# A change to a kernel

A Trainium2 kernel in raw Bass. Each change is traced through the code before it is run; then its result is given, and at the end why.

## The inputs

From the reference program:

~~~python
kernel_name = 'mk_conv_seq_d2_conv_nchw512_101b3e'
~~~

The reference program's inputs, by name, type and shape:

~~~text
x: float32 [8, 512, 32, 32]
L0_conv_gn_w: float32 [512]
L0_conv_gn_b: float32 [512]
L0_conv_qkv_w: float32 [1536, 512]
L0_conv_qkv_b: float32 [1536]
L0_conv_proj_w: float32 [512, 512]
L0_conv_proj_b: float32 [512]
L1_conv_wq: float32 [512, 512]
L1_conv_wk: float32 [512, 512]
L1_conv_wv: float32 [512, 512]
L1_conv_wo: float32 [512, 512]
L1_conv_ln_w: float32 [512]
L1_conv_ln_b: float32 [512]
~~~

## The kernel

This version passes the check below. Parts that the changes do not touch are left out, as marked.

~~~python
from contextlib import ExitStack
from dataclasses import dataclass
import numpy as np
import concourse.bass as bass
from concourse import mybir
ALU = mybir.AluOpType
ACT = mybir.ActivationFunctionType
F32 = mybir.dt.float32
F32R = mybir.dt.float32r
AX_X = mybir.AxisListType.X
P = 128
HALF = 512
BATCH, C, N = 8, 512, 1024
CT = C // P
NT = N // P
HEADS, HD = 8, 64
PAIRS = HEADS // 2
GROUP = C // 32
GN_EPS = 1e-5
ATT_SCALE = HD ** -0.5
class Count:
    def __init__(self, keys, step=1):
        self.value = {k: (n + 1) * step for n, k in enumerate(keys)}
        assert len(self.value) == len(keys)
    def __call__(self, key):
        return self.value[key]
ALL_HEADS, ALL_PAIRS = BATCH * HEADS, BATCH * PAIRS
STEPS = NT
TILES = ALL_HEADS * STEPS
# ... lines 30 to 50 stand in the diff
        if kind == 0 and g > 0:
            o = [("o", b0 - 1, t, i) for t in range(CT) for i in range(2)]
            for s in range(7):
                put(b, 1 + s, o[s])
            put(a + 2, 0, o[7])
# ... lines 56 to 74 stand in the diff
    return "vqko".index(piece[0]) * PAIRS + piece[-1] % PAIRS
PIECES = list(dict.fromkeys(piece_of(u) for u in UNIT_ORDER if u[0] in "vkqo" and u[0] != "vt"))
W_SLOTS = 2
FRESH = [m for m, piece in enumerate(PIECES) if piece_index(piece) not in map(piece_index, PIECES[:m])]
EARLY = 5
V_ORDER = [u for u in UNIT_ORDER if u[0] == "v"]
V_BEFORE = {u: w[1:] for w, u in zip(V_ORDER, V_ORDER[1:])}
def last_unit(piece):
    return (*piece, 1)
AHEAD = 3
def max_tile(h, s):
    if s < AHEAD:
        return h, NT - AHEAD + s
    return (h + 1, s - AHEAD) if h + 1 < ALL_HEADS else None
def before(h, s):
    return (h, s - 1) if s else (h - 1, STEPS - 1)
BANKS = 3
READ_BEHIND = dict(m=12, k=18, q=18, v=12, vt=18, o=14, g=10)
FREE_STEPS = {(h, s) for h in range(ALL_HEADS) for s in range(STEPS) if max_tile(h, s) and (h, s) not in PARTS}
POOL_PAIR = (1, 2)
def bank_events():
    at, begin, end = 0, {}, {}
    def take(e, columns):
        nonlocal at
        begin.setdefault(e, at)
        at += columns
        end[e] = at
    for u in PROLOGUE:
        take(u, 12)
    for h in range(ALL_HEADS):
        for s in range(STEPS):
            at += 6
            if (h, s) in FREE_STEPS:
                take(("m", *max_tile(h, s)), 2)
            else:
                at += 2
            for u, parts in PARTS.get((h, s), []):
                take(u, {"g": 1, "vt": 2}.get(u[0], 12 * len(parts) // len(UNIT_PARTS)))
            at += 4
    for u in EPILOGUE:
        take(u, 12)
    return begin, end
def assign_banks():
    begin, end = bank_events()
    lives = [[] for _ in range(BANKS)]
    for e in begin:
        if e[0] == "m":
            for i in POOL_PAIR:
                lives[i].append(e)
    def read(e):
# ... lines 125 to 130 stand in the diff
    for e in begin:
        if e[0] != "m":
            near = [[w for w in lives[i] if abs(begin[w] - begin[e]) < 100] for i in range(BANKS)]
            i = min(range(BANKS), key=lambda i: (sum(clash(e, w) for w in near[i]), i not in POOL_PAIR,
                                                 max([read(w) for w in near[i] if begin[w] < begin[e]], default=0)))
            bank[e] = i
            lives[i].append(e)
    for e in begin:
        where = POOL_PAIR if e[0] == "m" else (bank[e],)
        had[e] = [max((w for w in lives[i] if begin[w] < begin[e]), key=begin.get, default=None) for i in where]
    return bank, had
BANK, HAD_BANK = assign_banks()
def q_slot(h):
    return h % 3
def k_slot(h):
    return h % 4
@dataclass
class FirstLayer:
    ctx: ExitStack
    programs: dict
    shared: dict
    signals: dict
FIRST = []
def attention_layer(nc, x, w_pieces, bias_half, bias_v, bias_o, gn_wb, x1, consts):
    ident, gmat, s_const = consts
    ctx, places = ExitStack(), ExitStack()
    def sb(name, shape, dt=F32):
        return places.enter_context(nc.sbuf_tensor(name, shape, dt))
    def sem(name):
        return ctx.enter_context(nc.semaphore(name))
    wh = sb("w_high", [P, W_SLOTS, CT * P], F32R)
    wl = sb("w_low", [P, W_SLOTS, CT * P], F32R)
    xs = sb("x_tiles", [P, CT, N])
    hh = sb("h_high", [P, CT, N], F32R)
    hl = sb("h_low", [P, CT, N], F32R)
    k1 = sb("k_high_low", [P, 4, N], F32R)
    k2 = sb("k_high_one", [P, 4, N], F32R)
    q1 = sb("q_high_high", [P, 3, N], F32R)
    q2 = sb("q_low_max", [P, 3, N], F32R)
    v1 = sb("v_high", [P, 2, NT, 3, HD], F32R)
    v2 = sb("v_low", [P, 2, NT, 3, HD], F32R)
    ph = sb("p_high", [P, 2, N], F32R)
    pl = sb("p_low", [P, 2, N], F32R)
    p_full = sb("p_full", [P, 2, N])
    nd = sb("num_den", [P, 2, N])
    on = sb("o_normed", [P, N])
    oh = sb("o_high", [P, PAIRS, N], F32R)
    ol = sb("o_low", [P, PAIRS, N], F32R)
    v32 = sb("v_full", [P, HALF])
    sb("spare_small", [P, 2, 2, NT])
    mtop = sb("row_max_top", [P, 2, NT], F32R)
    bh = sb("bias_qk", [HD, 3 * HEADS])
    par = sb("columns", [P, 4, CT])
    bv, bo, gn_w, gn_b = (par[:, i, :] for i in range(4))
    bst = sb("bn_parts", [P, 2, 6])
    mv = sb("mean_var", [P, CT, 2])
    carry = sb("carry", [P, 1])
    gs = sb("gn_small", [P, 9, CT])
    dcol = sb("den_columns", [P, 2, NT])
    rcol = sb("rec_columns", [P, 2, NT])
    rrow = nc.dram_tensor("rec_rows", [2, N], F32).ap()
    w_split = nc.dram_tensor("w_split", [4 * PAIRS, 2, P, CT * P], F32).ap()
    tiles = ctx.enter_context(nc.psum_tensor("tiles", [P, 4, N], F32))
    ring, pv = tiles[:, 0:2, :], tiles[:, 2, HALF:N]
    banks = [tiles[:, 2, 0:HALF], tiles[:, 3, 0:HALF], tiles[:, 3, HALF:N]]
    raw2 = xs[:, :, :].rearrange("p c n -> p (c n)").rearrange("p (w m o) -> p w m o", w=2, m=CT)
    wv_p, wo_p = (t[:, :, :].rearrange("p c n -> p (c n)").rearrange("p (a m o) -> p a m o", a=2, m=CT)
                  for t in (hh, hl))
    s_unit, s_sc, s_max, s_phu, s_plu = (sem(n) for n in ("s_unit", "s_sc", "s_max", "s_phu", "s_plu"))
    s_ph, s_p32, s_kqh, s_v32, s_vh, s_nd, s_oh, s_hh, s_rawh = (
        sem(n) for n in ("s_ph", "s_p32", "s_kqh", "s_v32", "s_vh", "s_nd", "s_oh", "s_hh", "s_rawh"))
    s_mrow = [sem(f"s_mrow{i}") for i in range(2)]
# ... lines 203 to 209 stand in the diff
    s_raw2, s_raw2h, s_raw2l = sem("s_prod_raw"), sem("s_prod_high"), sem("s_prod_low")
    s_w = [sem(f"s_w{i}") for i in range(W_SLOTS)]
    s_twin = {(kind, i): sem(f"s_twin_{kind}{i}") for kind in "kq" for i in range(2)}
    s_dcol, s_rrow, s_rb = ([sem(f"{n}{a}") for a in range(2)] for n in ("s_dcol", "s_rrow", "s_rb"))
    s_xin = [sem(f"s_xin{i}") for i in range(CT)]
    s_xout = [sem(f"s_xout{i}") for i in range(CT)]
    s_par = sem("s_par")
    unit = Count(UNIT_ORDER)
    kq = Count([u for u in UNIT_ORDER if u[0] in ("k", "q")])
    vv = Count([u for u in UNIT_ORDER if u[0] == "v"])
    vt = Count([u for u in UNIT_ORDER if u[0] == "vt"])
    oo = Count([u for u in UNIT_ORDER if u[0] == "o"])
    bn2 = Count([(b, t, i) for b in range(BATCH) for t in range(CT) for i in range(2)])
    bt = Count([(b, t) for b in range(BATCH) for t in range(CT)])
    gst = Count([(b, w) for b in range(BATCH) for w in ("dev", "mean", "sq", "esum", "var", "ws", "bs")])
    in_turn = []
    for b in range(BATCH):
        in_turn += ([("r", b - 2)] if b > 1 else []) + [("x", b)]
    xin = Count(in_turn + [("r", BATCH - 2), ("r", BATCH - 1)], 16)
    xout = Count(list(range(BATCH)), 16)
    def fill_of(u):
        return banks[BANK[u]]
    def maxima(h, i):
        return h * NT + i + 1
    def max_place(h, s):
        return tiles[:, 3, :] if (h, s) in FREE_STEPS else ring[:, (h * STEPS + s + 1) % 2, :]
    h32 = Count([(0, 0)] + [(b, t) for b in range(1, BATCH) for t in range(CT)])
    def place(w):
        if w < W_SLOTS:
            return on[:, w * HALF:(w + 1) * HALF], wh[:, w, :], wl[:, w, :]
        if w < EARLY:
            a, cols = (w - W_SLOTS) // 2, slice((w % 2) * HALF, (w % 2 + 1) * HALF)
            return nd[:, a, cols], ph[:, a, cols], pl[:, a, cols]
        i = (w - EARLY) % 2
        return (xs[:, 2 * i, 0:HALF], xs[:, 2 * i, HALF:N].bitcast(F32R), xs[:, 2 * i + 1, 0:HALF].bitcast(F32R))
    def place_use(w):
        return (w, 1) if w < EARLY else (EARLY + (w - EARLY) % 2, (w - EARLY) // 2 + 1)
    def tensor(pe, then):
        mm = nc.tensor.matmul
        def fill_free(u):
            for w in HAD_BANK[u]:
                if w is not None:
                    bank_read(w)
        def bank_read(w):
            if w[0] == "m":
                pe.wait_ge(s_mx, maxima(*w[1:]))
            elif w[0] == "g":
                pe.wait_ge(s_gst, gst((w[1], "mean" if w[2] == 0 else "var")))
            elif w[0] == "v":
                pe.wait_ge(s_v32, vv(w))
            elif w[0] == "vt":
                pe.wait_ge(s_vl, vt(w))
            elif w[0] == "o":
                pe.wait_ge(s_x1, oo(w))
# ... lines 264 to 269 stand in the diff
            slot = m % W_SLOTS
            high, low = (oh, ol) if u[0] == "o" else (hh, hl)
            if 0 in parts:
                if m < W_SLOTS:
                    pe.wait_ge(s_rawh, m + 1)
                    pe.wait_ge(s_rawl, m + 1)
                else:
                    pe.wait_ge(s_w[slot], 32 * (m // W_SLOTS))
                if u[0] == "o":
                    pe.wait_ge(s_ol, PAIRS * (u[1] + 1))
# ... lines 280 to 286 stand in the diff
                w1, w2 = wh[:, slot, c * P:(c + 1) * P], wl[:, slot, c * P:(c + 1) * P]
# ... lines 288 to 294 stand in the diff
            fill_free(u)
            pe.wait_ge(s_v32, vv(("v", u[1], u[2])))
            for j in range(NT // 2):
                last = nc.tensor.transpose(fill[:, j * P:(j + 1) * P], v32[:, j * P:(j + 1) * P], ident[:, :])
            last.then_inc(s_unit, 1)
        def group_sums(u):
            fill = fill_of(u)
            fill_free(u)
            if u[2] == 0:
                pe.wait_ge(s_mv, bt((u[1], CT - 1)))
                src = mv[:, :, 0]
            else:
                pe.wait_ge(s_gst, gst((u[1], "esum")))
                src = gs[:, 3, :]
            mm(fill[:, 0:CT], gmat[:, :], src, start=True, stop=True).then_inc(s_unit, 1)
        def unit_work(u, parts=UNIT_PARTS):
            if u[0] == "g":
                group_sums(u)
            elif u[0] == "vt":
                turn_v(u)
            else:
                project(u, parts)
        def max_products(h, i, out):
            first = (i // 4) * HALF + i % 4
            for n in range(2):
                last = mm(out[:, n * HALF:(n + 1) * HALF], q1[:, q_slot(h), first:first + HALF - 3:4],
                          k1[:, k_slot(h), n * HALF:(n + 1) * HALF], start=True, stop=True)
            last.then_inc(s_max, 1)
        def take_first_max(i):
            if i % 4 == 0:
                pe.wait_ge(s_kqh, kq(("q", 0, i // 4)))
                pe.wait_ge(s_twin["q", i // 4], 32)
                pe.wait_ge(s_kql, kq(("k", 0, 1)))
            if i > 1:
                pe.wait_ge(s_mx, i - 1)
            max_products(0, i, ring[:, i % 2, :])
        def take_max(h, i, at):
            g = h // 2
            if h % 2 == 0 and i == 0:
                pe.wait_ge(s_kql, kq(("k", g, 1)))
            if h % 2 == 0 and i % 4 == 0:
                pe.wait_ge(s_kqh, kq(("q", g, i // 4)))
                pe.wait_ge(s_twin["q", i // 4], 32 * (g + 1))
            t = at[0] * STEPS + at[1]
            if at in FREE_STEPS:
                fill_free(("m", h, i))
            elif t > 0:
# ... lines 342 to 344 left out
            max_products(h, i, max_place(*at))
        def scores(h, s):
            t, wk, wq = h * STEPS + s, k_slot(h), q_slot(h)
# ... lines 348 to 361 left out
            for n in range(2):
                mm(out[:, n * HALF:(n + 1) * HALF], k1[:, wk, keys[n]], q1[:, wq, queries], start=True, stop=False)
            if s % 4 == 0:
                pe.wait_ge(s_mrow[s // 4], 16 * (h + 1))
            for n in range(2):
                last = mm(out[:, n * HALF:(n + 1) * HALF], k2[0:HD + 1, wk, keys[n]], q2[0:HD + 1, wq, queries],
                          start=False, stop=True)
            last.then_inc(s_sc, 1)
        def weights_of(v, t, n):
            h, j = t // STEPS, 2 * (t % 4) + n
            return v[:, (h // 2) % 2, j, h % 2:h % 2 + 2, :].rearrange("p a d -> p (a d)")
        def weigh_high(t):
            if t % 4 == 0 and t > 0:
                pe.wait_ge(s_nd, t // 4)
            if t % (2 * STEPS) == 0:
                pe.wait_ge(s_vl, vt(("vt", t // (2 * STEPS), 1)))
            pe.wait_ge(s_ph, t + 1)
            for n in range(2):
                p = ph[:, t % 2, n * HALF:(n + 1) * HALF]
                mm(pv[:, :], weights_of(v1, t, n), p, start=(t % 4 == 0 and n == 0), stop=False)
                last = mm(pv[:, :], weights_of(v2, t, n), p, start=False, stop=False)
            last.then_inc(s_phu, 1)
        def weigh_low(t):
            pe.wait_ge(s_pl, t + 1)
            for n in range(2):
                last = mm(pv[:, :], weights_of(v1, t, n), pl[:, t % 2, n * HALF:(n + 1) * HALF],
                          start=False, stop=(t % 4 == 3 and n == 1))
            last.then_inc(s_plu, 1)
        def step(h, s):
            t = h * STEPS + s
# ... lines 392 to 397 left out
            for u, parts in PARTS.get((h, s), []):
                unit_work(u, parts)
# ... lines 400 to 410 left out
        for h in range(ALL_HEADS):
            for s in range(STEPS):
                step(h, s)
# ... lines 414 to 416 left out
        def last_output(t, out):
# ... lines 418 to 420 left out
            pe.wait_ge(s_ol, ALL_PAIRS)
            pe.wait_ge(s_oh, ALL_PAIRS)
            for i in range(2):
                cols = slice(i * HALF, (i + 1) * HALF)
                for c in range(CT):
# ... lines 426 to 428 left out
                    last = mm(out[:, cols], w2, oh[:, c, cols], start=False, stop=(c == CT - 1))
                last.then_inc(s_unit, 1)
        then(pe, last_output)
    def scalar(act, then):
# ... lines 433 to 441 left out
            act.wait_ge(s_sc, t + 1)
            if t > 1:
                act.wait_ge(s_phu, t - 1)
            nc.scalar.activation(ph[:, r, :], ring[:, r, :], ACT.Exp, scale=ATT_SCALE).then_inc(s_ph, 1)
            if t > 1:
                act.wait_ge(s_pl, t - 1)
            nc.scalar.activation(p_full[:, r, :], ring[:, r, :], ACT.Exp, scale=ATT_SCALE).then_inc(s_p32, 1)
        def product_high(n):
            to, m = (wv_p, wo_p)[n // CT], n % CT
            if n == 0:
                act.wait_ge(s_unit, unit(last_unit(("v", ALL_PAIRS - 1))))
            act.wait_ge(s_raw2, 16 * (n // CT + 1))
            nc.scalar.activation(to[:, 0, m, :], raw2[:, n // CT, m, :], ACT.Copy).then_inc(s_raw2h, 1)
        def numer_denom(t):
            h, i = t // STEPS, (t % STEPS) // 4
            act.wait_ge(s_plu, t + 1)
            if i == 0 and h > 1:
                act.wait_ge(s_on, h - 1)
            nc.scalar.activation(nd[:, h % 2, i * HALF:(i + 1) * HALF], pv[:, :], ACT.Copy).then_inc(s_nd, 1)
        def kq_high(u):
            kind, n, i = u
            fill = fill_of(u)
            act.wait_ge(s_unit, unit(u))
            cols = slice(i * HALF, (i + 1) * HALF)
            for a in range(2):
                h = 2 * n + a
                if kind == "q" and h > 2:
                    act.wait_ge(s_sc, (h - 3) * STEPS + 4 * (i + 1))
                bias = (HEADS if kind == "k" else 0) + h % HEADS
                to = q1[0:HD, q_slot(h), cols] if kind == "q" else k1[0:HD, k_slot(h), cols]
                last = nc.scalar.activation(to, fill[a * HD:(a + 1) * HD, :], ACT.Identity,
                                            bias=bh[:, bias:bias + 1])
            last.then_inc(s_kqh, 1)
        def v_full(u):
            p = u[1] % PAIRS
            act.wait_ge(s_unit, unit(u))
            if vv(u) > 1:
                act.wait_ge(s_unit, unit(("vt", *V_BEFORE[u])))
            nc.scalar.activation(v32[:, :], fill_of(u)[:, :], ACT.Identity, bias=bv[:, p:p + 1]).then_inc(s_v32, 1)
        def v_high(u):
            n, i = u[1], u[2]
            act.wait_ge(s_unit, unit(u))
            nc.scalar.activation(v1[:, n % 2, 4 * i:4 * i + 4, 0:3:2, :],
                                 fill_of(u)[:, :].rearrange("p (j a d) -> p j a d", j=4, a=2),
                                 ACT.Copy).then_inc(s_vh, 1)
        def normed_full(b, t):
            act.wait_ge(s_gab, b + 1)
# ... lines 489 to 495 stand in the diff
            else:
                act.wait_ge(s_h32, h32((b, t)))
            nc.scalar.activation(hh[:, t, :], xs[:, t, :], ACT.Copy).then_inc(s_hh, 1)
        def o_high(g):
            act.wait_ge(s_on, 2 * g + 2)
            nc.scalar.activation(oh[:, g % PAIRS, :], on[:, :], ACT.Copy).then_inc(s_oh, 1)
        def unit_high(u):
            if u[0] in ("k", "q"):
                kq_high(u)
            elif u[0] == "v":
                v_full(u)
            elif u[0] == "vt":
                v_high(u)
        def step(h, s):
            t = h * STEPS + s
# ... lines 511 to 525 stand in the diff
                split_high(t + EARLY)
            if h == ALL_HEADS - 2:
                product_high(s)
        for w in range(EARLY):
            split_high(w)
        act.wait_ge(s_par, 16 * 4)
        normed_full(0, 0)
        for t in range(CT):
            normed_high(0, t)
        for u in PROLOGUE:
            unit_high(u)
        for w in range(W_SLOTS, EARLY):
            act.wait_ge(s_split[w], 32)
        for h in range(ALL_HEADS):
            for s in range(STEPS):
                step(h, s)
        numer_denom(TILES - 1)
        then(act, lambda: o_high(ALL_PAIRS - 1))
    def vector(dve, then):
        stt, tt = nc.vector.scalar_tensor_tensor, nc.vector.tensor_tensor
        def split_low(w):
            raw, high, low = place(w)
            dve.wait_ge(s_rawh, w + 1)
            tt(low, raw, high.bitcast(F32), ALU.subtract).then_inc(s_rawl, 1)
        def reduce_first_max(i):
            dve.wait_ge(s_max, i + 1)
            nc.vector.reduce_max(mtop[:, 0, i:i + 1], ring[:, i % 2, :], AX_X).then_inc(s_mx, 1)
        def normed_first(t):
            nc.vector.tensor_scalar(xs[:, t, :], xs[:, t, :], gs[:, 6, t:t + 1], gs[:, 7, t:t + 1], ALU.mult,
                                    ALU.add).then_inc(s_f32, 1)
        def reduce_max(h, i, at):
            dve.wait_ge(s_max, maxima(h, i))
            if h > 1:
                dve.wait_ge(s_mrow[i // 4], 16 * (h - 1))
            nc.vector.reduce_max(mtop[:, h % 2, i:i + 1], max_place(*at), AX_X).then_inc(s_mx, 1)
        def p_low(t):
            r = t % 2
            dve.wait_ge(s_p32, t + 1)
            if t > 1:
                dve.wait_ge(s_plu, t - 1)
            tt(pl[:, r, :], p_full[:, r, :], ph[:, r, :].bitcast(F32), ALU.subtract).then_inc(s_pl, 1)
        def kq_low(u):
            kind, n, i = u
            fill = fill_of(u)
            dve.wait_ge(s_kqh, kq(u))
            cols = slice(i * HALF, (i + 1) * HALF)
            for a in range(2):
                h = 2 * n + a
                bias = (HEADS if kind == "k" else 0) + h % HEADS
                w = q_slot(h) if kind == "q" else k_slot(h)
                to = q2[0:HD] if kind == "q" else k1[HD:P]
                high = q1[0:HD] if kind == "q" else k1[0:HD]
                last = stt(out=to[:, w, cols], in0=fill[a * HD:(a + 1) * HD, :],
                           scalar=bh[:, bias:bias + 1], in1=high[:, w, cols].bitcast(F32),
                           op0=ALU.add, op1=ALU.subtract)
            last.then_inc(s_kql, 1)
        def v_low(u):
            n, i = u[1], u[2]
            dve.wait_ge(s_vh, vt(u))
            js = slice(4 * i, 4 * i + 4)
            tt(v2[:, n % 2, js, 0:3:2, :], fill_of(u)[:, :].rearrange("p (j a d) -> p j a d", j=4, a=2),
               v1[:, n % 2, js, 0:3:2, :].bitcast(F32), ALU.subtract).then_inc(s_vl, 1)
# ... lines 588 to 615 left out
            dve.wait_ge(s_unit, unit(("g", b, 1)))
            nc.vector.tensor_scalar(gs[:, 4, :], fill[:, 0:CT], GN_EPS, None, ALU.add).then_inc(s_gst, 1)
        def group_scale(b):
            dve.wait_ge(s_rstd, b + 1)
            tt(gs[:, 6, :], gs[:, 5, :], gn_w, ALU.mult).then_inc(s_gst, 1)
            dve.wait_ge(s_gst, gst((b, "ws")))
            tt(gs[:, 2, :], gs[:, 8, :], gs[:, 6, :], ALU.mult).then_inc(s_gst, 1)
            dve.wait_ge(s_gst, gst((b, "bs")))
            tt(gs[:, 7, :], gn_b, gs[:, 2, :], ALU.subtract).then_inc(s_gab, 1)
        def unit_low(u):
            if u[0] in ("k", "q"):
                kq_low(u)
            elif u[0] == "vt":
                v_low(u)
            elif u[0] == "o":
                residual(u)
            elif u[0] == "g" and u[2] == 0:
                group_deviation(u[1])
            elif u[0] == "g":
                variance_out(u[1])
        def tile_stats(b, t):
            dve.wait_ge(s_xin[t], xin(("x", b)))
            if t > 0:
                dve.wait_ge(s_mv, bt((b, t - 1)))
            for i in range(2):
                nc.vector.bn_stats(bst[:, i, :], xs[:, t, i * HALF:(i + 1) * HALF]).then_inc(s_bn, 1)
            dve.wait_ge(s_bn, bn2((b, t, 1)))
            nc.vector.memset(carry[:, :], 0.0)
            nc.vector.bn_aggr(mv[:, t, :], bst[:, :, :].rearrange("p a s -> p (a s)")).then_inc(s_mv, 1)
        def normed_low(b, t):
            dve.wait_ge(s_hh, bt((b, t)))
            tt(hl[:, t, :], xs[:, t, :], hh[:, t, :].bitcast(F32), ALU.subtract).then_inc(s_hl, 1)
        def o_low(g):
            dve.wait_ge(s_on, 2 * g + 2)
            dve.wait_ge(s_oh, g + 1)
            tt(ol[:, g % PAIRS, :], on[:, :], oh[:, g % PAIRS, :].bitcast(F32), ALU.subtract).then_inc(s_ol, 1)
        def reciprocal(h):
            a = h % 2
            dve.wait_ge(s_dcol[a], 16 * (h // 2 + 1))
            nc.vector.reciprocal(rcol[:, a, :], dcol[:, a, :]).then_inc(s_rec, 1)
        def step(h, s):
            t = h * STEPS + s
            b = h // HEADS + 1
            block = max_tile(h, s)
            if t > 0:
                p_low(t - 1)
                for u in UNITS.get(before(h, s), []):
                    unit_low(u)
# ... lines 664 to 678 stand in the diff
            if t > 0 and t - 1 + EARLY < len(FRESH):
                split_low(t - 1 + EARLY)
            if t - 1 >= (ALL_HEADS - 2) * STEPS and t - 1 < (ALL_HEADS - 1) * STEPS:
                product_low((t - 1) % STEPS)
        nc.vector.memset(gs[:, 0, :], -0.5).then_inc(s_dset, 1)
        for t in range(CT):
            tile_stats(0, t)
        group_deviation(0)
        for w in range(W_SLOTS):
            split_low(w)
        variance_out(0)
        for w in range(W_SLOTS, EARLY):
            split_low(w)
        dve.wait_ge(s_par, 16 * 4)
        group_scale(0)
        dve.wait_ge(s_gab, 1)
        for t in range(1, CT):
            normed_first(t)
        for t in range(CT):
            normed_low(0, t)
        for u in PROLOGUE[2:6]:
            unit_low(u)
        for i in range(5):
            reduce_first_max(i)
        for u in PROLOGUE[6:]:
            unit_low(u)
        for w in range(W_SLOTS, EARLY):
            dve.wait_ge(s_split[w], 32)
        for h in range(ALL_HEADS):
            for s in range(STEPS):
                step(h, s)
        p_low(TILES - 1)
        reciprocal(ALL_HEADS - 1)
        then(dve, lambda: o_low(ALL_PAIRS - 1), last_residual)
    def gpsimd(pool, then):
        def normalise(h):
            a = h % 2
            rows = slice(a * HD, (a + 1) * HD)
# ... lines 717 to 728 stand in the diff
        nc.gpsimd.memset(v2[:, :, :, 1, :].bitcast(F32), 0.0).then_inc(s_pset, 1)
        pool.wait_ge(s_pset, 2)
        nc.gpsimd.memset(k2[HD:HD + 1, :, :].bitcast(F32), -1.0).then_inc(s_pset, 1)
        pool.wait_ge(s_pset, 3)
        pool.wait_ge(s_dset, 1)
# ... lines 734 to 740 stand in the diff
        then(pool)
    def sync(sp, early, then, raw4):
        def load_raw(w):
            i, use = place_use(w)
            if w >= EARLY:
                sp.wait_ge(s_hl, bt((0, CT - 1)))
            if use > 1:
                sp.wait_ge(s_rawl, w - 1)
            sp.dma_start(place(w)[0], w_pieces[piece_index(PIECES[FRESH[w]])]).then_inc(s_raw[i], 16)
        def store_split(w):
            _, high, low = place(w)
            to = w_split[piece_index(PIECES[FRESH[w]])]
            sp.wait_ge(s_rawl, w + 1)
            sp.dma_start(to[0], high.bitcast(F32)).then_inc(s_split[place_use(w)[0]], 16)
            sp.dma_start(to[1], low.bitcast(F32)).then_inc(s_split[place_use(w)[0]], 16)
        def load_piece(m):
            slot = m % W_SLOTS
            sp.wait_ge(s_unit, unit(last_unit(PIECES[m - W_SLOTS])))
            if m < 2 * W_SLOTS:
                sp.wait_ge(s_split[m - W_SLOTS], 32)
            if m in FRESH:
                i, use = place_use(FRESH.index(m))
                sp.wait_ge(s_split[i], 32 * use)
            src = w_split[piece_index(PIECES[m])]
            sp.dma_start(wh[:, slot, :].bitcast(F32), src[0]).then_inc(s_w[slot], 16)
            sp.dma_start(wl[:, slot, :].bitcast(F32), src[1]).then_inc(s_w[slot], 16)
        def twins(u):
            kind, n, i = u
            cols = slice(i * HALF, (i + 1) * HALF)
            sp.wait_ge(s_kqh, kq(u))
            for a in range(2):
                w = (q_slot if kind == "q" else k_slot)(2 * n + a)
                to, high = (q1[HD:P], q1[0:HD]) if kind == "q" else (k2[0:HD], k1[0:HD])
                sp.dma_start(to[:, w, cols].bitcast(F32), high[:, w, cols].bitcast(F32)).then_inc(s_twin[kind, i], 16)
        def max_to_row(h, i):
            sp.wait_ge(s_mx, maxima(h, 4 * i + 3))
            row = q2[HD:HD + 1, q_slot(h), i * HALF:(i + 1) * HALF].bitcast(F32)
            sp.dma_start(row.rearrange("o (p k) -> o p k", p=P), mtop[:, h % 2, 4 * i:4 * i + 4].bitcast(F32)
                         ).then_inc(s_mrow[i], 16)
        def den_to_columns(h):
            a = h % 2
            row = (1 - a) * HD
            sp.wait_ge(s_nd, 2 * h + 2)
            sp.dma_start(dcol[:, a, :], nd[row:row + 1, a, :].rearrange("o (p k) -> o p k", p=P)
                         ).then_inc(s_dcol[a], 16)
        def rec_to_row(h):
            a = h % 2
# ... lines 788 to 791 left out
        def rec_to_rows(h):
            a = h % 2
            sp.wait_ge(s_rrow[a], 16 * (h // 2 + 1))
            if h > 1:
                sp.wait_ge(s_ol, h // 2)
# ... lines 797 to 804 left out
        def load_residual(b, t):
            if b + 1 < BATCH:
                sp.wait_ge(s_hl, bt((b + 1, t)))
# ... lines 808 to 816 left out
        def step(h, s):
            here = UNITS.get((h, s), [])
            block = max_tile(h, s)
            t = h * STEPS + s
# ... lines 821 to 848 left out
            if h >= HEADS and h % HEADS == 2 and s == 2:
                store(h // HEADS - 1, CT - 1)
            if h >= HEADS and h % HEADS == 2 and s == 3:
                after_store(h // HEADS - 1, CT - 1)
# ... lines 853 to 859 left out
            if h % HEADS == 6 and s == 2 and h // HEADS + 1 < BATCH:
                for t in range(CT):
                    load_residual(h // HEADS, t)
# ... lines 863 to 880 left out
        for h in range(ALL_HEADS):
            for s in range(STEPS):
                step(h, s)
# ... lines 884 to 889 left out
    FIRST.append(FirstLayer(
        ctx, dict(tensor=tensor, scalar=scalar, vector=vector, gpsimd=gpsimd, sync=sync),
        dict(tiles=tiles, wv_p=wv_p, wo_p=wo_p),
        dict(s_sc=s_sc, s_p32=s_p32, s_pl=s_pl, s_plu=s_plu, s_mx=s_mx, s_nd=s_nd, s_kql=s_kql, s_vl=s_vl, s_ol=s_ol,
             s_oh=s_oh, s_on=s_on, s_x1=s_x1, s_unit=s_unit, s_mrow=s_mrow, s_raw2l=s_raw2l, s_raw2h=s_raw2h,
             stored=tokens_before, residual_done=lambda t: oo(("o", BATCH - 1, t, 1)),
             units_read=(kq(("q", ALL_PAIRS - 1, 1)), vt(("vt", ALL_PAIRS - 1, 1))),
             turned=unit(("vt", ALL_PAIRS - 1, 1)))))
# ... lines 898 to 910 left out
def round_order(i):
    t, a, b, c = batches_of(i)
    before = batch(i - 2)
# ... lines 914 to 919 left out
    elif i == 0:
        order = [("qt", b), ("kt", b), ("rows", t), ("xs", a), ("s", b), ("q", a), ("at", b), ("u", b)]
    elif i == 1:
        order = [("k", b), ("t", 0, t), ("qt", b), ("kt", b), ("t", 1, t), ("t", 2, t), ("t", 3, t),
                 ("x", 0, c), ("x", 1, c), ("id", a), ("x", 2, c), ("x", 3, c), ("s", b), ("rows", t), ("xs", a), ("e", 0, c),
                 ("e", 1, c), ("at", b), ("e", 2, c), ("u", b)]
    elif t is not None:
        order = [("q", b), ("t", 0, t), ("t", 1, t), ("id", a), ("k", b), ("t", 2, t), ("t", 3, t), ("e", 3, before),
                 ("qt", b), ("kt", b), ("x", 0, c), ("x", 1, c), ("rows", t), ("x", 2, c), ("x", 3, c), ("xs", a),
                 ("s", b), ("e", 0, c), ("e", 1, c), ("at", b), ("e", 2, c), ("u", b)]
    else:
        order = [("q", b), ("id", a), ("k", b), ("e", 3, before), ("qt", b), ("kt", b), ("x", 0, c), ("x", 1, c),
                 ("x", 2, c), ("x", 3, c), ("xs", a), ("s", b), ("e", 0, c), ("at", b), ("e", 1, c), ("u", b),
                 ("e", 2, c)]
    if i == BATCH:
        order.append(("e", 3, c))
    return [u for u in order if u[-1] is not None]
SPLIT1 = ("qt", "kt", "at", "xs")
UNITS1 = [u for i in ROUNDS for u in round_order(i)]
SLOTS1 = 4
TIME1 = dict(q=(5.4, 6), k=(5.4, 6), w=(5.4, 2.5), o=(5.4, 2), e=(5.4, 2.5), s=(2.9, 2), u=(2.6, 1.3), t=(0.9, 2.7), x=(0.9, 4),
             rows=(0.9, 32), id=(0.9, 6), qt=(0.9, 2.5), kt=(0.9, 2.5), xs=(0.9, 2.5), at=(0.4, 1.5))
HELD1 = {("rows", 0): 11, ("rows", 1): 19, ("o", 0, 0): 9, ("o", 1, 0): 4, ("o", 3, 0): 4, ("id", 1): 4}
def tile_slots():
    until, holder, slot, last, at, copied = [1, 2, 3, 0], [None] * SLOTS1, {}, {}, 0, 0
    for u in UNITS1:
        i = until.index(min(until))
        slot[u], last[u] = i, holder[i]
        at += TIME1[u[0]][0]
        free = at + HELD1.get(u, TIME1[u[0]][1])
        if u[0] == "t":
            copied = free = max(copied, at) + TIME1["t"][1]
        until[i], holder[i] = free, u
    return slot, last
SLOT1, HOLDER1 = tile_slots()
def top_layer(nc, x1, y, raw4, ln_wb, shapes_only, ident):
    first = FIRST.pop()
    mem, told = first.shared, first.signals
    with first.ctx as ctx:
        def sb(name, shape, dt=F32):
            return ctx.enter_context(nc.sbuf_tensor(name, shape, dt))
        def sem(name):
            return ctx.enter_context(nc.semaphore(name))
        def flat(ap):
            return ap.rearrange("p a b -> p (a b)")
        def whole(ap):
            return ap.rearrange("p a b c -> p (a b c)")
# ... lines 967 to 970 left out
        for i in range(2):
            x1_tiles.append(sb(f"x1_full{i}", [P, 2, N]))
            ww.append(sb(f"w_part{i}", [P, CT, C], F32R))
# ... lines 974 to 977 left out
        for i in range(2):
            back.append(sb(f"x_back{i}", [P, NT // 2, C]))
            xrow.append(sb(f"x_rows_part{i}", [P, RT, C], F32R))
        q_t, k_t = (sb(n, [P, 2, CT, TOP], F32R) for n in ("q_turned_parts", "k_turned_parts"))
        a_t = whole(q_t[:, :, :, :])[:, 0:2 * RT * TOP].rearrange("p (a j r) -> p a j r", a=2, j=RT)
# ... lines 983 to 985 left out
        raw_row = whole(qkn[:, :, :, :])
# ... lines 987 to 999 left out
        wq_row, wk_row = whole(wq[:, :, :, :]), whole(wk[:, :, :, :])
# ... lines 1001 to 1003 left out
        s_unit, s_load_w = sem("s_unit1"), sem("s_load_w")
        a_tok, a_sq, a_hi, a_ex, a_xh, a_row, a_z = (
            sem(n) for n in ("a_tok", "a_sq", "a_hi", "a_ex", "a_xh", "a_row", "a_z"))
        d_imp, d_cnt, d_sel, d_id, d_lo, d_ln, d_sm, d_set, d_row, d_y = (
            sem(n) for n in ("d_imp", "d_cnt", "d_sel", "d_id", "d_lo", "d_ln", "d_sm", "d_set", "d_row", "d_y"))
        p_pow, d_xl = sem("p_pow"), sem("d_xl")
        a_w, d_w, s_wr, a_wqk, p_wqk, s_lnb = (
            sem(n) for n in ("a_w", "d_w", "s_wr", "a_wqk", "p_wqk", "s_lnb"))
        s_gath = [sem(f"s_gath{r}") for r in range(RT)]
        s_scat = [sem(f"s_scat{r}") for r in range(RT)]
        s_tokd = [sem(f"s_tokd{i}") for i in range(2)]
        s_back = [sem(f"s_back{i}") for i in range(2)]
        s_in = [sem(f"s_x1in{c}") for c in range(CT)]
        s_again = [sem(f"s_again{i}") for i in range(2)]
        s_out = [sem(f"s_yout{i}") for i in range(2)]
# ... lines 1019 to 1023 left out
        ids = Count([(k, b) for b in ALL for k in (0, 1, "whole")])
        ln = Count([(w, k, b) for b in ALL for w in "qk"
                    for k in ("s0", "a0", "s1", "a1", "eps", "w0", "b0", "w1", "b1")])
# ... lines 1027 to 1030 left out
        def second_tensor(pe, last_output):
# ... lines 1032 to 1164 left out
            def change(u):
# ... lines 1166 to 1168 left out
                pe.wait_ge(d_lo, lo(("at", u[1])))
# ... lines 1170 to 1175 left out
            for i in ROUNDS:
                for u in round_order(i):
# ... lines 1178 to 1212 left out
                    elif kind == "at":
# ... lines 1214 to 1216 left out
        def second_scalar(act, last_o_high):
            act_ = nc.scalar.activation
            high_of = dict(xs=flat(xsp[:, 0, :, :]), qt=flat(q_t[:, 0, :, :]), kt=flat(k_t[:, 0, :, :]),
                           at=flat(a_t[:, 0, :, :]))
# ... lines 1221 to 1290 left out
        def second_vector(dve, last_o_low, last_residual):
            v = nc.vector
            part_of = dict(xs=[flat(xsp[:, i, :, :]) for i in range(2)],
                           qt=[flat(q_t[:, i, :, :]) for i in range(2)], kt=[flat(k_t[:, i, :, :]) for i in range(2)],
                           at=[flat(a_t[:, i, :, :]) for i in range(2)])
# ... lines 1296 to 1380 left out
            def softmax_in(b):
                src = slot(("s", b)).rearrange("p (r c) -> p r c", r=RT)[:, :, 0:TOP]
                step = lambda k: dve.wait_ge(d_sm, sf((k, b)))
                dve.wait_ge(s_unit, unit(("s", b)))
                v.tensor_scalar(ex[:, :, :], src, TOP_SCALE, None, ALU.mult).then_inc(d_sm, 1)
                step("scale")
                v.tensor_scalar(fin[:, :, :], ex[:, :, :], 0.0, 0.0, ALU.mult, ALU.is_equal).then_inc(d_sm, 1)
                v.memset(sc[:, :, :], 0.0).then_inc(d_sm, 1)
                step("zero")
                v.memset(carry[:, :], 0.0)
                v.copy_predicated(sc[:, :, :], fin[:, :, :], ex[:, :, :]).then_inc(d_sm, 1)
                step("guard")
                v.tensor_scalar(sc[:, :, :], sc[:, :, :], CLIP, -CLIP, ALU.min, ALU.max).then_inc(d_sm, 1)
                step("clip")
                v.reduce_max(sm[:, 3, :], sc[:, :, :], AX_X).then_inc(d_sm, 1)
                step("max")
                v.tensor_scalar(sm[:, 0, :], sm[:, 3, :], -1.0, None, ALU.mult).then_inc(d_sm, 1)
            def softmax_out(b):
                step = lambda k: dve.wait_ge(d_sm, sf((k, b)))
                dve.wait_ge(a_ex, RT * (b + 1))
                v.reciprocal(sm[:, 2, :], sm[:, 1, :]).then_inc(d_sm, 1)
                step("recip")
# ... lines 1403 to 1455 left out
            low(("at", 0))
# ... lines 1457 to 1479 left out
            low(("at", 1))
# ... lines 1481 to 1485 left out
            for i in ROUNDS[4:]:
# ... lines 1487 to 1516 left out
                if b is not None:
                    low(("at", b))
# ... lines 1519 to 1526 left out
        def second_gpsimd(pool):
# ... lines 1528 to 1530 left out
            def gather(b):
                pool.wait_ge(d_id, ids(("whole", b)))
# ... lines 1533 to 1537 left out
                else:
                    pool.wait_ge(told["s_oh"], ALL_PAIRS)
                    pool.wait_ge(told["s_ol"], ALL_PAIRS)
# ... lines 1541 to 1579 left out
        def load(sp, b):
            for c in range(CT):
                if b > 0:
                    sp.wait_ge(s_unit, unit(("t", CT - 1, b - 1)))
                else:
                    sp.wait_ge(told["s_sc"], (ALL_HEADS - 2) * STEPS)
# ... lines 1586 to 1592 left out
        def second_sync(sp, last_reciprocals, last_load, last_piece, last_store):
# ... lines 1594 to 1619 left out
            def load_weights(i):
                if i == 0:
                    sp.wait_ge(told["s_on"], ALL_HEADS)
# ... lines 1623 to 1695 left out
def make_constants(nc, ctx):
    ident = ctx.enter_context(nc.sbuf_tensor("identity", [P, P], F32))
# ... lines 1698 to 1721 left out
def kernel(**inputs):
    import concourse.bacc as bacc
    from concourse.bass_utils import run_bass_kernel_spmd
    a = {name: np.asarray(v) for name, v in inputs.items()}
# ... lines 1726 to 1728 left out
    arrays = dict(
# ... lines 1730 to 1732 left out
        bias_half=np.ascontiguousarray(qkv_b.reshape(3 * HEADS, HD).T),
# ... lines 1734 to 1743 left out
    ap = {name: nc.dram_tensor(f"in_{name}", v.shape, F32, kind="ExternalInput").ap() for name, v in arrays.items()}
# ... lines 1745 to 1751 left out
    r = run_bass_kernel_spmd(nc, [{f"in_{name}": v for name, v in arrays.items()}], core_ids=[0])
    return r.results[0]["out"].reshape(a["x"].shape)
~~~

## The check

Each version is built for the chip and then run in the instruction-level simulator with its race detector on. The run must end, and the outputs must be finite and agree with the reference within bounds. A version can fail by a data race, a semaphore race, a deadlock, NaN or inf, wrong values, a read of memory that it has not written, or a refusal by the build. The simulator fills memory that was never written with NaN and refuses most reads of bytes that still belong to an earlier tile.

## Change 1, to the kernel above

~~~diff
--- before.py
+++ after.py
@@ -30,21 +30,25 @@
 PROLOGUE = [("g", 0, 0), ("g", 0, 1), ("k", 0, 0), ("k", 0, 1), ("q", 0, 0), ("q", 0, 1), ("v", 0, 0), ("v", 0, 1),
             ("vt", 0, 0), ("vt", 0, 1)]
 EPILOGUE = [("o", BATCH - 1, t, i) for t in range(CT) for i in range(2)]
-UNIT_PARTS = (0, 1)
-def begins(k0, k1, q0, q1, v0, v1, vt0, vt1, whole=()):
-    begin = {("k", 0): k0, ("k", 1): k1, ("q", 0): q0, ("q", 1): q1, ("v", 0): v0, ("v", 1): v1}
-    return {**{u: (s, u in whole) for u, s in begin.items()}, ("vt", 0): vt0, ("vt", 1): vt1}
-PAIR_STEPS = (begins(0, 1, 6, 8, 2, 3, 3, 5, whole=(("k", 0), ("k", 1), ("v", 0), ("q", 1))),
-              begins(1, 3, 5, 8, 10, 12, 12, 14),
-              begins(0, 3, 6, 8, 10, 12, 12, 14),
-              begins(2, 4, 6, 8, 10, 12, 12, 14))
+UNIT_PARTS = tuple(range(CT))
+def whole(s):
+    return {s: UNIT_PARTS}
+def halves(s):
+    return {s: (0, 1), s + 1: (2, 3)}
+def by_tile(s):
+    return {s + c: (c,) for c in range(CT)}
+def begins(k0, k1, q0, q1, v0, v1, vt0, vt1):
+    return {("k", 0): k0, ("k", 1): k1, ("q", 0): q0, ("q", 1): q1, ("v", 0): v0, ("v", 1): v1,
+            ("vt", 0): {vt0: UNIT_PARTS}, ("vt", 1): {vt1: UNIT_PARTS}}
+PAIR_STEPS = (begins(whole(0), whole(1), halves(6), whole(8), whole(2), halves(3), 3, 5),
+              begins(halves(1), halves(3), halves(5), halves(8), halves(10), halves(12), 12, 14),
+              begins(halves(0), halves(2), halves(5), halves(7), by_tile(9), by_tile(9), 13, 15),
+              begins({-3: (0,), -2: (1,), -1: (2, 3)}, {-2: (0,), 0: (1, 2, 3)}, halves(4), halves(7),
+                     halves(10), halves(12), 12, 14))
 def parts_by_step():
     at = {}
     def put(h, s, u, parts=UNIT_PARTS):
         at.setdefault((h, s), []).append((u, parts))
-    def spread(h, s, u):
-        put(h, s, u, (0,))
-        put(h + (s + 1) // STEPS, (s + 1) % STEPS, u, (1,))
     for g in range(ALL_PAIRS):
         a, b, n, b0 = 2 * g, 2 * g + 1, g + 1, g // PAIRS
         kind = g % PAIRS
@@ -56,19 +60,21 @@
         if n == ALL_PAIRS:
             continue
         begin = PAIR_STEPS[kind]
-        for name, i in (("k", 0), ("k", 1), ("q", 0), ("q", 1), ("v", 0), ("v", 1)):
-            at_step, whole = begin[name, i]
-            (put if whole else spread)(a + at_step // STEPS, at_step % STEPS, (name, n, i))
-        for i in range(2):
-            at_step = begin["vt", i]
-            put(a + at_step // STEPS, at_step % STEPS, ("vt", n, i))
+        for (name, i), steps in begin.items():
+            for step, parts in steps.items():
+                put(a + step // STEPS, step % STEPS, (name, n, i), parts)
         if kind == 2 and b0 + 1 < BATCH:
             put(a, 0, ("g", b0 + 1, 0))
-            put(a, 3, ("g", b0 + 1, 1))
+            put(a, 2, ("g", b0 + 1, 1))
     return at
 PARTS = parts_by_step()
-UNITS = {at: [u for u, parts in us if 1 in parts] for at, us in PARTS.items()}
+UNITS = {at: [u for u, parts in us if UNIT_PARTS[-1] in parts] for at, us in PARTS.items()}
 UNIT_ORDER = PROLOGUE + [u for h in range(ALL_HEADS) for s in range(STEPS) for u in UNITS.get((h, s), [])] + EPILOGUE
+SPLIT_AT = {}
+for (h, s), us in UNITS.items():
+    for u in us:
+        late = u[0] == "v" and ("v", u[1], 1 - u[2]) in us and u[2] == 1
+        SPLIT_AT.setdefault((h, s + 1) if late else (h, s), []).append(u)
 def piece_of(u):
     return ("o", u[1], u[2]) if u[0] == "o" else (u[0], u[1])
 def piece_index(piece):
@@ -125,6 +131,8 @@
         return end[e] + READ_BEHIND[e[0]]
     def clash(e, w):
         if begin[e] < end[w] and begin[w] < end[e]:
+            return 1000
+        if e[0] == "vt" and w == ("v", e[1], 1) and e[2] == 0:
             return 1000
         return max(0, min(read(e), read(w)) - max(begin[e], begin[w]))
     bank, had = {}, {}
@@ -203,7 +211,7 @@
     s_pl, s_mx, s_kql, s_vl, s_x1, s_rec, s_bn, s_mv, s_gst, s_gab, s_h32, s_dset, s_rawl = (
         sem(n) for n in ("s_pl", "s_mx", "s_kql", "s_vl", "s_x1", "s_rec", "s_bn", "s_mv", "s_gst", "s_gab",
                          "s_h32", "s_dset", "s_rawl"))
-    s_on, s_ol, s_hl, s_rstd = (sem(n) for n in ("s_on", "s_ol", "s_hl", "s_rstd"))
+    s_on, s_ol, s_hl, s_hfree, s_rstd = (sem(n) for n in ("s_on", "s_ol", "s_hl", "s_hfree", "s_rstd"))
     s_raw = [sem(f"s_raw{i}") for i in range(EARLY + 2)]
     s_split = [sem(f"s_split{i}") for i in range(EARLY + 2)]
     s_pset, s_f32 = sem("s_pset"), sem("s_f32")
@@ -264,6 +272,7 @@
             else:
                 pe.wait_ge(s_kql, kq(w))
         def project(u, parts):
+            frees = u[0] == "v" and u[2] == 1 and u[1] % PAIRS == PAIRS - 1 and u[1] + 1 < ALL_PAIRS
             i = u[-1]
             fill = fill_of(u)
             m = PIECES.index(piece_of(u))
@@ -280,7 +289,7 @@
                     pe.wait_ge(s_oh, PAIRS * (u[1] + 1))
                 fill_free(u)
             cols = slice(i * HALF, (i + 1) * HALF)
-            for c in [2 * part + j for part in parts for j in range(2)]:
+            for c in parts:
                 if u[0] == "k" and u[1] % PAIRS == 0 and i == 0:
                     pe.wait_ge(s_hl, bt((u[1] // PAIRS, c)))
                     pe.wait_ge(s_hh, bt((u[1] // PAIRS, c)))
@@ -288,7 +297,9 @@
                 mm(fill[:, :], w1, high[:, c, cols], start=(c == 0), stop=False)
                 mm(fill[:, :], w1, low[:, c, cols], start=False, stop=False)
                 last = mm(fill[:, :], w2, high[:, c, cols], start=False, stop=(c == CT - 1))
-            if 1 in parts:
+                if frees and c < CT - 1:
+                    last.then_inc(s_hfree, 1)
+            if UNIT_PARTS[-1] in parts:
                 last.then_inc(s_unit, 1)
         def turn_v(u):
             fill = fill_of(u)
@@ -489,7 +500,9 @@
             a, c = gs[:, 6, t:t + 1], gs[:, 7, t:t + 1]
             nc.scalar.activation(xs[:, t, :], xs[:, t, :], ACT.Identity, bias=c, scale=a).then_inc(s_h32, 1)
         def normed_high(b, t):
-            if b > 0 and t >= 1:
+            if b > 0 and t < CT - 1:
+                act.wait_ge(s_hfree, (CT - 1) * (b - 1) + t + 1)
+            elif b > 0:
                 act.wait_ge(s_unit, unit(("v", PAIRS * b - 1, 1)))
             if b == 0 and t > 0:
                 act.wait_ge(s_f32, t)
@@ -511,15 +524,15 @@
             if t % 4 == 1 and t > 1:
                 numer_denom(t - 2)
             exps(t)
-            for u in UNITS.get((h, s), []):
+            for u in SPLIT_AT.get((h, s), []):
                 unit_high(u)
             b = h // HEADS + 1
-            if h % HEADS == 5 and b < BATCH and 1 <= s <= 4:
-                normed_full(b, s - 1)
-            if h % HEADS == 5 and b < BATCH and s >= 5:
-                normed_high(b, s - 5)
-            if h % HEADS == 6 and b < BATCH and s == 0:
-                normed_high(b, CT - 1)
+            if h % HEADS == 4 and b < BATCH and s >= 6:
+                normed_full(b, s - 6)
+            if h % HEADS == 5 and b < BATCH and s < 2:
+                normed_full(b, s + 2)
+            if h % HEADS == 5 and b < BATCH and 2 <= s < 6:
+                normed_high(b, s - 2)
             if h % 2 == 0 and h > 0 and s == 7:
                 o_high(h // 2 - 1)
             if t + EARLY < len(FRESH):
@@ -664,15 +677,13 @@
             if b < BATCH:
                 if h % HEADS == 3 and s in (1, 3, 4, 5):
                     tile_stats(b, (1, 3, 4, 5).index(s))
-                if h % HEADS == 5 and s >= 6:
-                    normed_low(b, s - 6)
-                if h % HEADS == 6 and s < 2:
-                    normed_low(b, s + 2)
+                if h % HEADS == 5 and 3 <= s < 7:
+                    normed_low(b, s - 3)
             if h % 2 == 1 and h > 1 and s == 0:
                 o_low(h // 2 - 1)
             if block:
                 reduce_max(*block, (h, s))
-            if b < BATCH and h % HEADS == 5 and s == 0:
+            if b < BATCH and h % HEADS == 4 and s == 5:
                 group_scale(b)
             if h > 0 and s == 3:
                 reciprocal(h - 1)
@@ -717,12 +728,12 @@
             pool.wait_ge(s_rb[a], 16 * (h // 2 + 1))
             pool.wait_ge(s_nd, 2 * h + 2)
             if a == 1:
-                pool.wait_ge(s_rstd, min((h + 3) // HEADS + 1, BATCH))
+                pool.wait_ge(s_rstd, min((h + 5) // HEADS + 1, BATCH))
             nc.gpsimd.tensor_tensor(on[rows, :], nd[rows, a, :], on[rows, :], ALU.mult).then_inc(s_on, 1)
         def rstd(b):
             pool.wait_ge(s_gst, gst((b, "var")))
             if b > 0:
-                pool.wait_ge(s_on, HEADS * (b - 1) + 4)
+                pool.wait_ge(s_on, HEADS * (b - 1) + 3)
             nc.gpsimd.tensor_tensor(gs[:, 5, :], gs[:, 4, :], gs[:, 0, :], ALU.pow).then_inc(s_rstd, 1)
         nc.gpsimd.memset(v1[:, :, :, 1, :].bitcast(F32), 1.0).then_inc(s_pset, 1)
         pool.wait_ge(s_pset, 1)
@@ -734,7 +745,7 @@
         rstd(0)
         for h in range(1, ALL_HEADS):
             b = h // HEADS + 1
-            if h % HEADS == 5 and b < BATCH:
+            if h % HEADS == 4 and b < BATCH:
                 rstd(b)
             normalise(h - 1)
         normalise(ALL_HEADS - 1)
~~~

### Trace

1. The diff, hunk by hunk.
   - `UNIT_PARTS` becomes (0,1,2,3), one part per contraction tile. `PAIR_STEPS` is redrawn: kind 2 runs both `v` units by tile at steps 9..12, and kind 3 starts `k` at steps -3..0.
   - `parts_by_step` puts the parts, and ("g",b,1) moves from step 3 to step 2. `UNITS` keys on part 3. `SPLIT_AT` delays one `v` unit on ScalarE.
   - `clash` keeps ("vt",n,0) off the bank of ("v",n,1).
   - New semaphore `s_hfree`; `project` loops `for c in parts` and increments it.
   - `normed_high` waits on `s_hfree`; `normed_full`, `normed_high`, `normed_low`, `group_scale` and `rstd` move earlier.
   - Two Pool waits change constants.

2. Accumulation flags and unit counts. `mm(..., start=(c == 0)...)` and `stop=(c == CT - 1)` go by c, and parts are issued in ascending step order. `last.then_inc(s_unit, 1)` fires only with part 3. `UNIT_ORDER` is built from `UNITS`, the lists filtered by part 3 and in PE list order, so counts match issue order. At kind 2's step 12 the list is v0 then v1. At step 15 it is vt1 then the next batch's k0. Both agree.

3. Negative steps. -3 // 8 = -1 and -3 % 8 = 5, so k0 of pair 4 (g=3, a=6) has parts at (5,5), (5,6), (5,7); k1 has part 0 at (5,6) and parts 1..3 at (6,0). For g=31 the `continue` skips them. Keys stay in range.

4. Can k0 of pair 4 read `hh` and `hl` before batch 1 is there? k0 waits `s_hl` and `s_hh` at `bt((1, c))` for each c. DVE runs `normed_low(1, t)` at (5,3+t) after ScalarE's `normed_high(1, t)` at (5,2+t). Part 0 at (5,5) needs DVE step (5,3); parts 2,3 at (5,7) need (5,6). None looks forward. k1 part 0 comes after k0 part 0 on the PE, and k1's other parts after all of k0. Ordered.

5. Can `normed_high` overwrite `hh` too early? Pair 3's last readers are q1, ending at (5,0), and v0/v1 at (5,1)..(5,4), v0 before v1 in each list. v1 increments `s_hfree` after c=0,1,2. ScalarE waits 3(b-1)+t+1: for b=1 1,2,3, for b=7 19,20,21; t=3 waits for v1's `s_unit`. The Trainium skill's TensorE page says matmuls complete in program order, so that increment covers v0's reads and the `hl` reads too. `hl` is written only after `s_hh`. For pair 31 `frees` is false and no batch follows. No double increment arises: c=3 is excluded from the first.

6. Does sharing `v32` deadlock? `v_full(v1)` waits for unit ("vt",3,0). PE runs vt0 at (5,5), needing `s_v32` for v0, done by ScalarE at (5,4). `SPLIT_AT[(5,5)]` is [v1, vt0], so v1 waits for a transpose that does not depend on v1. vt0 would depend on it if it took v1's bank, which the new 1000 avoids while another bank is free: v0's bank or the third. k0 follows vt0 on PE, so waiting there for v1's read is harmless. The delay keeps vv order v0, v1.

7. Three banks with more units open. At (5,7), k0 and k1 are open and vt1 takes the third. At (5,1)..(5,4), v0 and v1 hold two. `max_tile` products use banks 1 and 2 only on steps without parts, and no step inside an open unit is empty: k1's gap step -1 holds vt1 and k0. Overlap costs 1000, so holders do not overlap and the last holder's read wait suffices.

8. k slots: pair 4 writes slots 0 and 1, pair 2's heads 4 and 5. ScalarE writes k0 at (5,7), after `exps` waited `s_sc` for t+1 = 48, every score of head 5. Head 5's maxima end at (5,2). `k1`'s upper half and `k2` follow `s_kqh`. The read-then-write is covered.

9. q slots: `kq_high` still waits `s_sc` for (h-3)*8+4(i+1). Kind 3's q0 ends at step 5, when 8a+6 scores are counted against 8a+4 needed; q1 ends at step 8. Closed by that line.

10. Group norm chain: g0 at (4,0), deviation on DVE at (4,1), g1 at (4,2), variance at (4,3), `rstd` on Pool before `normalise(3)`, `group_scale` at (4,5), `normed_full` from (4,6). Pool's `s_on` wait of 8(b-1)+3 counts heads 0..2 of the batch, already issued. `normalise(3)` waits (3+5)//8+1 = 2, raised just before; h=59 gives min(9,8)=8. The `xs` write follows the statistics through `s_gab`. No cycle.

11. Weight slots: the piece order is unchanged (kind 0 k, v, q; others k, q, v). k of pair 4 needs q of pair 3, finished at (5,0), before the load. The load's place in `sync` is left out; its wait is backward.

12. Twin semaphores: k0 of pair 4 raises `s_twin["k",0]` once ScalarE passes (5,7), before anything printed shows head 6's scores having waited for pair 3's 128. Could that wait be met by pair 4's increments? Pair 3's k0 copies are issued around (4,1), over a head earlier, but the DMA page states that completion is not FIFO. The lines that wait on this semaphore (in `scores` or `step`) are left out, so neither the fault nor its absence is shown.

13. Weighing: reads, banks and counts close. The riskiest new access is `normed_high` overwriting `hh` while v units read, closed by `act.wait_ge(s_hfree, ...)`. The remaining doubt is step 12, a possible semaphore race. The forecast is a pass, with that reservation.

Verdict before the run: it passes the check (chance of passing: 60 in 100).

### Result

The version passed the check. It also gave the right result on a Trainium2 chip.

## Why change 1 passed

A near version deadlocked:

~~~text
DeadlockException: Deadlock detected!
simulate(): machine quiescent with 8 timeline(s) still parked — deadlock:
  Core 0: ACT waits for PE, PE waits for ACT.
  Core 0: ACT is stuck at I-20320 (Activation, kernel.py:489): s_unit (Sem101) is 326 and must be >= 327. PE I-13167 (Matmult, kernel.py:307) would add 1, but comes 4 instructions after I-13163, where PE is stuck; 9 more instructions would add to it.
  Core 0: PE is stuck at I-13163 (EventSemaphore, just before kernel.py:307): s_v32 (Sem109) is 63 and must be >= 64. ACT I-20320 (Activation, kernel.py:489) would add 1, but ACT is stuck at it.
[cut]
~~~

From that version to this one:

~~~diff
--- before.py
+++ after.py
@@ -132,4 +132,6 @@
     def clash(e, w):
         if begin[e] < end[w] and begin[w] < end[e]:
+            return 1000
+        if e[0] == "vt" and w == ("v", e[1], 1) and e[2] == 0:
             return 1000
         return max(0, min(read(e), read(w)) - max(begin[e], begin[w]))
~~~

The tightest place is `vt0` of a pair whose two `v` units run `by_tile(9)`. Both end at step 12, both are evacuated through the single `v32`, and `v_full` of `v1` waits for `unit(("vt", *V_BEFORE[u]))`, which is `vt0`. If `vt0` took the bank that `v1` fills, `fill_free` would make PE wait for `s_v32` to count `v1`: a cycle.

The near version shows this. Recounting `UNIT_ORDER`, pairs 0 to 30 give 248 units, `g` 16 and `o` 56, in all 320; pair 31's `k`, `q` and `v` units bring 326, so 327 is its `vt0`. `s_v32` 64 is `v1` of pair 31, and 63 is `v0`, which is all that `turn_v`'s own wait needs. The wait for 64 therefore comes from `fill_free`: `vt0` had been given `v1`'s bank.

The added lines in `clash` charge 1000 for that choice, so `min` takes another bank. The charge is a preference, not a prohibition; the pass shows that it sufficed. Why only pair 31 chose that bank was not run. The deciding rule comes from the code and the message: a bank wait must not need an evacuation that itself waits for the unit taking the bank.

The trace in hindsight. Step 6 decided it: it named both halves of the cycle and the penalty that breaks it, though it assigned no banks by hand. Step 13 instead named the `hh` overwrite as the riskiest access; the near run shows the bank choice to be the one that broke. Steps 11 and 12 rested on left-out lines of `sync` and `scores`; the result settles the doubt of step 12 for the checker, which reported no semaphore race, and the chip run gave the right result.

To carry over. When a schedule change lets two units finish together and share one staging buffer, check that the bank assigner cannot give the first unit's follower the bank of the second, whose evacuation waits for that follower.
